# A change to a kernel

A Trainium2 kernel in raw Bass. Each change is traced through the code before it is run; then its result is given, and at the end why.

## The inputs

From the reference program:

~~~python
kernel_name = 'mk_perceiver_d2_seqx_r4_be23e5'
~~~

The reference program's inputs, by name, type and shape:

~~~text
x: float32 [32, 32, 256]
ctx_1024: float32 [32, 257, 256]
L0_xattn_w_q: float32 [256, 256]
L0_xattn_w_k: float32 [256, 256]
L0_xattn_w_v: float32 [256, 256]
L0_xattn_w_o: float32 [256, 256]
L0_xattn_b_o: float32 [256]
L0_attn_norm_w: float32 [256]
L0_attn_W_in: float32 [1024, 256]
L0_attn_conv_w: float32 [512, 1, 4]
L0_attn_conv_b: float32 [512]
L0_attn_W_x: float32 [192, 512]
L0_attn_W_dt: float32 [512, 64]
L0_attn_b_dt: float32 [512]
L0_attn_A_log: float32 [512, 64]
L0_attn_Dp: float32 [512]
L0_attn_W_out: float32 [256, 512]
L0_ffn_g1: float32 [256]
L0_ffn_g2: float32 [256]
L0_ffn_Wq: float32 [256, 256]
L0_ffn_Wkc: float32 [64, 256]
L0_ffn_Wvc: float32 [64, 256]
L0_ffn_Wo: float32 [256, 256]
L0_ffn_Wr: float32 [8, 256]
L0_ffn_expert_bias: float32 [8]
L0_ffn_sW1: float32 [256, 256]
L0_ffn_sW2: float32 [256, 256]
L0_ffn_sW3: float32 [256, 256]
L0_ffn_eW1: float32 [8, 256, 256]
L0_ffn_eW2: float32 [8, 256, 256]
L0_ffn_eW3: float32 [8, 256, 256]
L1_attn_Wq: float32 [256, 256]
L1_attn_Wk: float32 [256, 256]
L1_attn_Wv: float32 [256, 256]
L1_attn_conv_q: float32 [256, 4]
L1_attn_conv_k: float32 [256, 4]
L1_attn_conv_v: float32 [256, 4]
L1_attn_W_init: float32 [1, 16, 16, 16]
L1_attn_ln_gamma: float32 [16]
L1_attn_ln_beta: float32 [16]
L1_attn_Wg: float32 [256, 256]
L1_attn_Wo: float32 [256, 256]
L1_ffn_gate_w: float32 [256, 8]
L1_ffn_gate_b: float32 [8]
L1_ffn_w1: float32 [8, 256, 512]
L1_ffn_b1: float32 [8, 512]
L1_ffn_w2: float32 [8, 512, 256]
L1_ffn_b2: float32 [8, 256]
~~~

## The kernel

This version passes the check below. Parts that the changes do not touch are left out, as marked.

~~~python
from contextlib import ExitStack
import concourse.bass as bass
import numpy as np
from concourse import mybir
ALU = mybir.AluOpType
ACT = mybir.ActivationFunctionType
AX = mybir.AxisListType
F32 = mybir.dt.float32
BF16 = mybir.dt.bfloat16
U32 = mybir.dt.uint32
P = 128
B = 32
L = 32
T = B * L
D = 256
DC = D // P
HALF = 512
NH = T // HALF
TT = T // P
SK = 257
XH = 16
DK = D // XH
HPC = P // DK
DI = 512
IC = DI // P
NS = 64
KW = 4
E = 8
FH = 512
BIG = 1e30
NORMS = [(0, "xn", 2), (1, "mn", 2), (1, "mr", 0), (2, "fn", 2), (2, "fr", 0), (2, "f2", 0), (3, "dn", 2),
         (4, "tn", 2), (5, "gn", 2)]
# ... lines 33 to 43 stand in the diff
        self.nc, self.ctx, self.made, self.base = nc, ctx, {}, {}
        self.count = {}
        for stage, n, means in NORMS:
            if stage >= first:
                for kind, events in (("in", 1), ("mean", means), ("xc", means), ("sq", NH), ("var", NH), ("sd", NH), ("rec", NH), ("bc", NH),
                                     ("out", NH if means else NH * DC)):
                    self.add(f"{n}_{kind}", f"norm_{kind}", events)
        for stage, n, groups, a, d in DENSE:
# ... lines 52 to 58 stand in the diff
        total = self.count.get(shared, 0)
        self.base[name] = (shared, total)
        self.count[shared] = total + events
    def __getitem__(self, name):
        name = self.base.get(name, (name, 0))[0]
        if name not in self.made:
            self.made[name] = self.ctx.enter_context(self.nc.semaphore(name))
        return self.made[name]
    def at(self, name, n):
        return self[name], self.base.get(name, (name, 0))[1] + n
class Chain:
    def __init__(self, eng, sem):
        self.eng, self.sem, self.n = eng, sem, 0
    def link(self, ins):
        self.n += 1
        ins.then_inc(self.sem, 1)
        self.eng.wait_ge(self.sem, self.n)
# ... lines 76 to 80 left out
def build(nc, A, out, first=0, last=5):
    ctx = ExitStack()
    with ctx:
        S = Sems(nc, ctx, first)
        ar = ctx.enter_context(nc.sbuf_tensor("arena", [P, 51 * 1024], F32))
        ps = ctx.enter_context(nc.psum_tensor("ps", [P, 8, HALF], F32))
        vlast = nc.dram_tensor("vlast", (B, D), F32, kind="Internal").ap()
        dist = nc.dram_tensor("dist", (TT, P, SK), F32, kind="Internal").ap()
        def view(off, *shape):
            n = int(np.prod(shape))
            v = ar[:, off:off + n]
            if len(shape) == 1:
                return v
            names = "abcd"[:len(shape)]
            return v.rearrange(f"p ({' '.join(names)}) -> p {' '.join(names)}", **dict(zip(names, shape)))
        def bview(off, *shape):
            n = int(np.prod(shape))
            v = ar[:, off:off + (n + 1) // 2].bitcast(BF16)
            if len(shape) == 1:
                return v
            names = "abcd"[:len(shape)]
            return v.rearrange(f"p ({' '.join(names)}) -> p {' '.join(names)}", **dict(zip(names, shape)))
        K = 1024
        xT = view(0, DC, T)
        CONST = 44 * K
        EXTRA = 46 * K + 64
        ident = view(CONST, P)
        mean_w = view(CONST + 128, P)
        hmask = view(CONST + 256, HPC)
        ones = view(CONST + 264, 32)
        eps = view(CONST + 424, 4)
        identb = bview(CONST + 428, P)
# ... lines 113 to 117 left out
        def load(sp, name, *pairs, shared=None):
            if shared:
                S.add(name, shared, 16 * len(pairs))
            for dst, src in pairs:
                sp.dma_start(dst, src).then_inc(S[name], 16)
# ... lines 123 to 125 left out
        def dense_pe(pe, name, groups, owners, banks):
            nb = len(banks)
            for g, (rows, pairs) in enumerate(groups):
# ... lines 129 to 131 left out
                for k, (lhsT, rhs) in enumerate(pairs):
                    dst = ps[0:rows, banks[g % nb], 0:rhs.shape[-1]]
                    last_mm = nc.tensor.matmul(dst, lhsT, rhs, start=(k == 0), stop=(k == len(pairs) - 1))
# ... lines 135 to 137 left out
        def norm_pe(pe, name, src, sq, rms=False):
            if not rms:
                pe.wait_ge(*S.at(f"{name}_in", 1))
                for h in range(NH):
                    for c in range(DC):
                        mm = nc.tensor.matmul(ps[:, h, :], mean_w, half(src, c, h), start=(c == 0), stop=(c == 1))
# ... lines 144 to 152 left out
            for h in range(NH):
                pe.wait_ge(*S.at(f"{name}_rec", h + 1))
                for t in range(4 * h, 4 * h + 4):
                    mm = nc.tensor.transpose(ps[:, 2 + h, (t % 4) * P:(t % 4 + 1) * P],
                                             n_r[:, t:t + 1].broadcast_to([P, P]), ident)
                mm.then_inc(S[f"{name}_bc"], 1)
        def norm_act(act, name, src, sq, eps_n, rms=False):
            for h in range(NH):
# ... lines 161 to 164 left out
                nc.scalar.activation(sq[:, :, h * HALF:(h + 1) * HALF], src[:, :, h * HALF:(h + 1) * HALF],
# ... lines 166 to 170 left out
        def norm_dve(ch, name, src, xc, dst, rms=False, gain=None):
            dve = ch.eng
            if not rms:
                for h in range(NH):
                    dve.wait_ge(*S.at(f"{name}_mean", h + 1))
                    sl = slice(h * HALF, (h + 1) * HALF)
                    nc.vector.tensor_tensor(xc[:, :, sl], src[:, :, sl],
# ... lines 178 to 183 left out
            for h in range(NH):
                dve.wait_ge(*S.at(f"{name}_bc", h + 1))
                sl = slice(h * HALF, (h + 1) * HALF)
                if gain is None:
                    nc.vector.tensor_tensor(dst[:, :, sl], xc[:, :, sl],
                                            ps[:, 2 + h:3 + h, :].broadcast_to([P, DC, HALF]),
                                            ALU.mult).then_inc(S[f"{name}_out"], 1)
                else:
                    for c in range(DC):
                        nc.vector.scalar_tensor_tensor(out=dst[:, c, sl], in0=xc[:, c, sl],
                                                       scalar=gain[:, c:c + 1], in1=ps[:, 2 + h, :],
                                                       op0=ALU.mult, op1=ALU.mult).then_inc(S[f"{name}_out"], 1)
            dve.wait_ge(*S.at(f"{name}_out", NH if gain is None else NH * DC))
        x0 = dict(
            wq=view(20 * K, DC, D), wk=view(20 * K + 512, DC, D), wv=view(21 * K, DC, D), wo=view(21 * K + 512, DC, D),
            bo=view(22 * K, DC),
            slope=bview(22 * K + 16, 4, P), pos=bview(22 * K + 16 + 256, SK + 1),
            cl=view(37 * K, DC, B), vl=view(37 * K + 64, D),
            slope32=view(36 * K, 4, P), pos32=view(36 * K + 512, SK),
            dmask=view(22 * K + 512, HALF),
            ctx=[view(23 * K + 520 * j, DC, SK) for j in range(2)],
            kT=[view(25 * K + 520 * j, DC, SK) for j in range(2)],
            v=[view(27 * K + 512 * j, 2, D) for j in range(2)],
            v2=[view(28 * K + 256 * j, D) for j in range(2)],
            qb=[view(28 * K + 512 + 512 * j, HALF) for j in range(2)],
            p=[view(30 * K + 1040 * j, 4, SK) for j in range(2)],
# ... lines 210 to 214 left out
        def x_load(sp):
            load(sp, "ld_const", (ident, A["c_ident"]), (mean_w, A["c_mean"]), (hmask, A["c_hmask"]),
                 (ones, A["c_ones"]), (eps, A["c_eps"]),
                 (iota8, A["c_iota8"]), (xT, A["x"]))
        def x_loads(sp):
            load(sp, "ld_x", (x0["wq"], A["L0_xattn_w_q"]), (x0["wk"], A["L0_xattn_w_k"]),
                 (x0["wv"], A["L0_xattn_w_v"]), (x0["wo"], A["L0_xattn_w_o"]), (x0["bo"], A["L0_xattn_b_o"]), (x0["cl"], A["ctx_lastT"]),
                 (x0["slope32"][0:6], A["c_slope"]), (x0["pos32"][0:6], A["c_pos"]), (x0["dmask"], A["c_dmask"]), shared="loads")
            def ctx_load(b, j):
                sp.dma_start(x0["ctx"][j], A["ctxT"][:, :, bass.ds(b * SK, SK)]).then_inc(S[f"x_ctx{j}"], 16)
            def v2_load(b, j):
                sp.dma_start(x0["v2"][j][0:1], vlast[bass.ds(b, 1), :]).then_inc(S[f"x_v2{j}"], 16)
# ... lines 227 to 239 left out
        def x_pe(pe):
# ... lines 241 to 248 left out
                mm = nc.tensor.matmul(ps[0:B, 0, 0:D], x0["cl"][:, k, :], x0["wv"][:, k, :], start=(k == 0), stop=(k == 1))
            mm.then_inc(S["x_vl"], 1)
            def proj(b, j, i):
# ... lines 252 to 255 left out
                pe.wait_ge(*S.at(f"x_ctx{j}", 16 * (i + 1)))
# ... lines 257 to 266 left out
            def scores(b, j):
                pe.wait_ge(S["x_kev"], b + 1)
                pe.wait_ge(S["x_qblk"], 2 * b + 2)
# ... lines 270 to 277 left out
            def tail(b, j, i, vev):
                pe.wait_ge(S["x_norm"], b + 1)
                pe.wait_ge(S["x_vev"], vev)
                for t in range(3):
                    rows = min(P, SK - t * P)
# ... lines 283 to 317 left out
        def x_act(act):
            act.wait_ge(S["ld_const"], dma_n["ld_const"])
            norm_act(act, "xn", Xn, Xo, 0)
            def keys(b, j):
                act.wait_ge(S["x_k"], b + 1)
                nc.scalar.copy(x0["kT"][j], ps[:, 4:6, 0:SK]).then_inc(S["x_kev"], 1)
# ... lines 324 to 329 left out
            def turned(b):
                act.wait_ge(S["x_pt"], 3 * b + 1)
                act.wait_ge(S["x_or"], b + 1)
                nc.scalar.copy(x0["pT"][:, 0, :], ps[:, 4, :]).then_inc(S["x_pt0ev"], 1)
                act.wait_ge(S["x_pt"], 3 * b + 3)
                nc.scalar.copy(x0["pT2"][0:1, :], ps[0:1, 6, :]).then_inc(S["x_pt2ev"], 1)
# ... lines 336 to 349 left out
        def x_dve(ch):
# ... lines 351 to 360 left out
            nc.vector.tensor_copy(x0["vl"][0:B], ps[0:B, 0, 0:D]).then_inc(S["x_vlast"], 1)
            nc.vector.tensor_copy(x0["slope"][0:6], x0["slope32"][0:6]).then_inc(S["x_alibi"], 1)
            nc.vector.tensor_copy(x0["pos"][0:6, 0:SK], x0["pos32"][0:6]).then_inc(S["x_alibi"], 1)
# ... lines 364 to 366 left out
            def maxima(b, j):
                dve.wait_ge(S["x_s"], b + 1)
                nc.vector.tensor_reduce(x0["st"][j][:, 2, :], ps[:, 0:4, 0:SK], AX.X, ALU.max).then_inc(S["x_mx0"], 1)
# ... lines 370 to 372 left out
            def sums(b, j):
                dve.wait_ge(S["x_exp"], 4 * b + 4)
                nc.vector.reciprocal(x0["st"][j][:, 2, :], x0["st"][j][:, 1, :]).then_inc(S["x_rec"], 1)
            def outs(b):
# ... lines 377 to 381 left out
                nc.vector.tensor_reduce(Xo[:, :, bass.ds(b * L, L)],
                                        x0["om"].rearrange("p (c h q) -> p c q h", c=DC, h=HPC),
                                        AX.X, ALU.add).then_inc(S["x_or"], 1)
# ... lines 385 to 408 left out
        def x_pool(pool):
            pool.wait_ge(S["ld_const"], dma_n["ld_const"])
            pool.wait_ge(*S.at("xq_ev_d", 4))
            def qblk(b, j):
                if not isinstance(b, int) or b >= 2:
                    pool.wait_ge(S["x_s"], b - 1)
                for c in range(DC):
                    nc.gpsimd.tensor_tensor(
                        x0["qb"][j][:, c * 256:(c + 1) * 256].rearrange("p (h q) -> p h q", h=HPC),
                        Xq[:, c, bass.ds(b * L, L)].unsqueeze(1).broadcast_to([P, HPC, L]),
                        hmask.unsqueeze(2).broadcast_to([P, HPC, L]), ALU.mult).then_inc(S["x_qblk"], 1)
            def normed(b, j):
                pool.wait_ge(S["x_rec"], b + 1)
                nc.gpsimd.tensor_tensor(x0["p"][j], x0["p"][j],
                                        x0["st"][j][:, 2, :].unsqueeze(2).broadcast_to([P, 4, SK]),
                                        ALU.mult).then_inc(S["x_norm"], 1)
# ... lines 425 to 538 left out
        def m_act(act):
# ... lines 540 to 577 left out
            def c_copy(nn, par):
# ... lines 579 to 581 left out
                nc.scalar.copy(m_cb[:, par, :], ps[:, 6 + par, :]).then_inc(S["m_cc"], 1)
            def decay(w, slot, cp, n, h):
                if not isinstance(w, int) or w >= 4:
                    act.wait_ge(S["m_hs"], w - 3)
                for cc in range(2):
                    c = 2 * cp + cc
                    nc.scalar.activation(
                        m_da[:, slot, cc * HALF:(cc + 1) * HALF].rearrange("p (b t) -> p b t", t=L)[:, :, 1:L],
                        half(m_delta, c, h).rearrange("p (b t) -> p b t", t=L)[:, :, 1:L], ACT.Exp,
                        scale=m_a[:, c, bass.ds(n, 1)]).then_inc(S["m_dec"], 1)
# ... lines 592 to 607 left out
        def m_dve(ch):
# ... lines 609 to 626 left out
            for h in range(NH):
# ... lines 628 to 633 left out
                nc.vector.scalar_tensor_tensor(out=p, in0=p, scalar=LOG1P[0], in1=e,
                                               op0=ALU.add, op1=ALU.mult).then_inc(S["m_log"], 1)
# ... lines 636 to 645 left out
            def scans(w, n0):
                for cp in range(2):
# ... lines 648 to 650 left out
                    nc.vector.tensor_tensor_scan(m_h[:, sl, :], m_da[:, sl, :], m_h[:, sl, :], 0.0,
                                                 ALU.mult, ALU.add).then_inc(S["m_hs"], 1)
            for h in range(NH):
# ... lines 654 to 663 left out
                for c in range(IC):
                    nc.vector.scalar_tensor_tensor(out=half(m_xm, c, h), in0=half(m_u, c, h),
                                                   scalar=m_dp[:, c:c + 1], in1=ps[:, c, :],
                                                   op0=ALU.mult, op1=ALU.add).then_inc(S["my_ev"], 1)
# ... lines 668 to 672 left out
        def m_pool(pool):
            pool.wait_ge(*S.at("mn_out", 2))
            nc.gpsimd.tensor_tensor(xT, xT, U[1], ALU.add).then_inc(S["m_res"], 1)
            nc.gpsimd.memset(m_da.rearrange("p a t -> p (a t)"), 0.0).then_inc(S["m_ready"], 1)
            for h in range(NH):
# ... lines 678 to 681 left out
                nc.gpsimd.tensor_tensor(m_delta[:, :, sl], m_delta[:, :, sl], m_p[:, :, sl],
                                        ALU.add).then_inc(S["m_delta"], 1)
# ... lines 684 to 727 left out
        def route_dve(ch, n, R, renorm):
# ... lines 729 to 760 left out
            v.tensor_tensor(R["e1"], R["e1"], R["e2"], ALU.add).then_inc(S[n + "_cm"], 1)
            dve.wait_ge(S[n + "_cT"], 1)
            ln(v.tensor_copy(R["cT"][0:E, :], ps[0:E, 5:7, :].rearrange("p a b -> p (a b)")))
        def route_parts(ch, n, R):
            rest, part = R["cT"], R["part"]
# ... lines 766 to 774 left out
        def route_pool(pool, n, R, stage_in):
            pool.wait_ge(*S.at(stage_in, 1))
            nc.gpsimd.memset(R["part"].rearrange("p k t -> p (k t)"), 0.0).then_inc(S[n + "_zero"], 1)
# ... lines 778 to 798 left out
        def f_load(sp):
# ... lines 800 to 803 left out
            sp.dma_start(f_w13[1], A["L0_ffn_sW13"]).then_inc(S["fe_wt1"], 16)
            sp.dma_start(f_w2[1], A["L0_ffn_sW2"]).then_inc(S["fe_wt1"], 16)
# ... lines 806 to 817 left out
        def f_pe(pe):
# ... lines 819 to 844 left out
            def turn(t):
                pe.wait_ge(S["f_norm"], t + 1)
                for hd in range(4):
                    mm = nc.tensor.transpose(ps[:, 4 + t % 2, hd * P:(hd + 1) * P], f_S[t % 2][:, hd, :], ident)
                mm.then_inc(S["f_pt"], 1)
                pe.wait_ge(S["f_ptev"], t + 1)
                if t >= 2:
                    pe.wait_ge(S["f_oev"], 2 * t - 2)
                nc.tensor.matmul(ps[:, 6 + t % 2, :], f_v[:, t, :], f_pT[t % 2], start=True,
                                 stop=True).then_inc(S["f_pv"], 1)
            pe.wait_ge(S["f_vev"], 2)
            sc(0)
            for t in range(TT):
                if t + 1 < TT:
                    sc(t + 1)
                turn(t)
# ... lines 861 to 866 left out
            def up(v, h, j, e):
                for f in range(2):
                    for part in range(2):
                        if not isinstance(v, int) or v or f:
                            pe.wait_ge(S[("fe_sa", "fe_sb")[part]], 2 * v + f)
                        for k in range(DC):
                            mm = nc.tensor.matmul(ps[:, 4 + part, :],
                                                  f_w13[j][:, k, part * D + f * P:part * D + (f + 1) * P],
                                                  half(U[2], k, h), start=(k == 0), stop=(k == 1))
                        mm.then_inc(S["fe_ab"], 1)
                    if f == 0 and e is not None:
                        if not isinstance(v, int) or v >= 2:
# ... lines 879 to 889 left out
            up(0, 0, 1, None)
            up(1, 1, 1, None)
            down(0, 0, 1, True, False)
            def expert_pair(i, first_pair):
                for j in range(2):
                    v = 4 * i + 2 + 2 * j
                    pe.wait_ge(*S.at(f"fe_wt{j}", 32 * i + 32 + 32 * j))
                    up(v, 0, j, 2 * i + j)
                    down(v - 1, 1, 1 - j, first_pair and j == 0, False)
                    up(v + 1, 1, j, 2 * i + j)
                    down(v, 0, j, False, False)
            expert_pair(0, True)
            with pe.Fori(1, E // 2) as i:
                expert_pair(i, False)
            down(2 * E + 1, 1, 1, False, True)
        def f_act(act):
# ... lines 906 to 908 left out
            for n in range(2):
                act.wait_ge(S["f_v"], n + 1)
                nc.scalar.copy(f_v[:, 4 * n:4 * n + 4, :].rearrange("p a b -> p (a b)"), ps[:, 6 + n, :])\
                    .then_inc(S["f_vev"], 1)
            for t in range(TT + 1):
# ... lines 914 to 919 left out
                if t >= 1:
# ... lines 921 to 923 left out
                    nc.scalar.copy(f_pT[(t - 1) % 2], ps[:, 4 + (t - 1) % 2, :]).then_inc(S["f_ptev"], 1)
# ... lines 925 to 927 left out
            def gate(r, f):
                act.wait_ge(S["fe_ab"], 2 * r + 1)
                if not isinstance(r, int) or r >= 2:
# ... lines 931 to 934 left out
            with act.Fori(1, E + 1) as i:
                for r in range(4):
                    gate(4 * i + r, r % 2)
        def f_dve(ch):
            dve = ch.eng
            norm_dve(ch, "fn", xT, U[1], U[1])
# ... lines 941 to 943 left out
            for g in range(6):
                dve.wait_ge(*S.at("fq_mm", g + 1))
                dst = half(f_q, g // 2, g % 2) if g < 4 else f_k[:, (g - 4) * HALF:(g - 3) * HALF]
                nc.vector.tensor_scalar(dst, ps[:, g, :], 0.125 if g < 4 else 1.0, None,
                                        ALU.mult).then_inc(S["fq_ev_d"], 1)
            def soft(t):
# ... lines 950 to 953 left out
                nc.vector.tensor_tensor(f_S[t % 2].rearrange("p (o c) k -> p o c k", o=2),
                                        ps[:, 2 * (t % 2):2 * (t % 2) + 2, 0:2 * P].rearrange("p o (c k) -> p o c k", c=2),
                                        f_neg.unsqueeze(1).unsqueeze(1).broadcast_to([P, 2, 2, P]), ALU.add).then_inc(S["f_sm"], 1)
                dve.wait_ge(S["f_sm"], t + 1)
                ch.link(nc.vector.tensor_reduce(st[:, 2, :], f_S[t % 2], AX.X, ALU.max))
# ... lines 959 to 968 left out
            for g in range(4):
                m, h = g // 2, g % 2
                dve.wait_ge(*S.at("fw_mm", g + 1))
                ch.link(nc.vector.tensor_tensor(half(U[1], m, h), half(U[1], m, h),
                                                ps[:, (0, 1, 6, 7)[g], :], ALU.add))
# ... lines 974 to 977 left out
            def product(v, r, h, f, e):
# ... lines 979 to 982 left out
                if not isinstance(v, int) or v >= 2:
                    dve.wait_ge(S["fe_w2"], v - 1)
                if e:
                    dve.wait_ge(S["fe_c"], v - 1)
                    ins = nc.vector.tensor_tensor(f_h[h][:, f, :], f_sb, ps[:, 6 + h, :], ALU.mult)
# ... lines 988 to 994 left out
            with dve.Fori(1, E + 1) as i:
# ... lines 996 to 1000 left out
            for g in range(4):
                ch.link(nc.vector.tensor_tensor(half(xT, g // 2, g % 2), half(xT, g // 2, g % 2),
                                                ps[:, g, :], ALU.add))
        def heads_out(dve, t):
            dve.wait_ge(S["f_pv"], t + 1)
            for o in range(2):
                r = slice(64 * o, 64 * o + 64)
                nc.vector.tensor_copy(f_o[r, :, t * P:(t + 1) * P],
                                      ps[r, 6 + t % 2, :].rearrange("p (o c q) -> p o c q", c=2, o=2)[:, o, :, :])\
                    .then_inc(S["f_oev"], 1)
        def f_pool(pool):
            route_pool(pool, "fr", f_R, "fn_in")
            for t in range(TT):
                pool.wait_ge(S["f_rec"], t + 1)
                nc.gpsimd.tensor_tensor(f_S[t % 2], f_S[t % 2],
                                        f_st[t % 2][:, 2, :].unsqueeze(2).broadcast_to([P, 4, P]),
                                        ALU.mult).then_inc(S["f_norm"], 1)
            pool.wait_ge(*S.at("f2_in", 1))
            nc.gpsimd.tensor_tensor(xT, xT, U[1], ALU.add).then_inc(S["f_res"], 1)
        IP = SK + 1
# ... lines 1021 to 1080 stand in the diff
            for g in range(TT):
                for k in range(DC):
                    mm = nc.tensor.matmul(ps[:, 4, g:g + 1], U[2][:, k, g * P:(g + 1) * P], ones[:, 0:1],
                                          start=(k == 0), stop=(k == 1))
# ... lines 1085 to 1102 stand in the diff
                for j in range(2):
                    tile(2 * i + j, j, i)
            for n in range(L):
                pe.wait_ge(S["d_v"], n + 1)
                j = L - 1 - n
                for t, rows in enumerate(ROWS):
                    mm = nc.tensor.transpose(
                        ps[0:rows, t, :].bitcast(BF16)[:, j * B:(j + 1) * B],
# ... lines 1111 to 1160 stand in the diff
            nc.vector.tensor_scalar(d_m2, U[1], -2.0, None, ALU.mult).then_inc(S["d_m2"], 1)
# ... lines 1162 to 1168 stand in the diff
                                        ALU.max).then_inc(S["d_clip"], 1)
            clip(0, 0)
            clip(1, 1)
# ... lines 1172 to 1236 stand in the diff
            with pool.Fori(1, TT // 2) as i:
                for j in range(2):
                    slot(2 * i + j, j)
        t_raw = [U[2], U[3], U[4]]
        t_g = U[5]
        t_x = [U[6], U[7], U[8]]
        t_sq = [U[9], U[10]]
        t_v = view(22 * K, TT, D)
        t_o = view(24 * K, TT, D)
        t_osq = view(18 * K, TT, D)
        t_qm = [view(26 * K + 2048 * j, DC, HPC, P) for j in range(2)]
        t_S = [view(30 * K + 2048 * j, XH, P) for j in range(2)]
        t_w = [view(34 * K + 512 * n, DC, D) for n in range(5)]
# ... lines 1250 to 1254 left out
        t_rep = view(39 * K, 2, TT, D)
        t_st = view(37 * K + 544, 2, TT * XH)
        def t_load(sp):
            sp.wait_ge(*S.at("tn_in", 1))
            load(sp, "ld_t", *((t_w[n], A["L1_attn_W" + x]) for n, x in enumerate("qkvgo")), (t_cw, A["L1_attn_conv"]),
                 (t_W0, A["L1_attn_W_init"]), (t_tril, A["c_tril"]),
                 (t_gam, A["L1_attn_ln_gamma"]), (t_bet, A["L1_attn_ln_beta"]), shared="loads")
        def t_pe(pe):
            norm_pe(pe, "tn", xT, U[2])
# ... lines 1264 to 1276 left out
            for g in range(8):
# ... lines 1278 to 1280 left out
                for t in range(4 * h, 4 * h + 4):
                    mm = nc.tensor.transpose(ps[:, g % 4, (t % 4) * P:(t % 4 + 1) * P],
                                             t_rep[:, n, t, c * P:(c + 1) * P], ident)
                mm.then_inc(S["t_nrm"], 1)
            pe.wait_ge(S["t_silu"], 6)
            for t in range(TT):
                for c in range(DC):
                    o = (t % 2) * D + c * P
                    mm = nc.tensor.transpose(ps[:, 4 + (t // 2 + 1) % 4, o:o + P], t_x[2][:, c, t * P:(t + 1) * P], ident)
# ... lines 1290 to 1318 left out
            for t in range(TT):
                for c in range(DC):
                    mm = nc.tensor.transpose(ps[:, 2 * c + t // 4, (t % 4) * P:(t % 4 + 1) * P],
                                             t_o[:, t, c * P:(c + 1) * P], ident)
# ... lines 1323 to 1326 left out
        def t_act(act):
            norm_act(act, "tn", U[1], U[2], 0)
            for g in range(16):
                n, m, h = g // 4, (g // 2) % 2, g % 2
                act.wait_ge(*S.at("tp_mm", g + 1))
                dst = (t_raw + [t_g])[n]
                nc.scalar.copy(half(dst, m, h), ps[:, g % 8, :]).then_inc(S["tp_ev_a"], 1)
# ... lines 1334 to 1343 left out
            for n in range(4):
                act.wait_ge(S["t_vT"], n + 1)
                nc.scalar.copy(t_v[:, 2 * n:2 * n + 2, :].rearrange("p a b -> p (a b)"), ps[:, 4 + (n + 1) % 4, :])\
                    .then_inc(S["t_vev"], 1)
            for t in range(TT):
                act.wait_ge(S["t_om"], t + 1)
                nc.scalar.copy(t_o[:, t, :], ps[:, 4 + t % 2, 0:D]).then_inc(S["t_oev"], 1)
# ... lines 1351 to 1355 left out
        def t_dve(ch):
            dve, ln = ch.eng, ch.link
            v = nc.vector
            norm_dve(ch, "tn", xT, U[1], U[1])
            dve.wait_ge(*S.at("ld_t", dma_n["ld_t"]))
            for n in range(6):
# ... lines 1362 to 1364 left out
                x3, y3 = (z.rearrange("p (b t) -> p b t", t=L) for z in (x, y))
                ln(v.scalar_tensor_tensor(out=y, in0=x, scalar=t_cw[:, w, c, KW - 1:KW], in1=x,
                                          op0=ALU.mult, op1=ALU.add))
                for s in range(1, KW):
                    ins = v.scalar_tensor_tensor(out=y3[:, :, s:], in0=x3[:, :, :L - s],
                                                 scalar=t_cw[:, w, c, KW - 1 - s:KW - s], in1=y3[:, :, s:],
                                                 op0=ALU.mult, op1=ALU.add)
# ... lines 1372 to 1396 left out
            ln(v.tensor_reduce(t_st[:, 0, :], o4, AX.X, ALU.add))
# ... lines 1398 to 1400 left out
            v.tensor_reduce(t_st[:, 0, :], q4, AX.X, ALU.add).then_inc(S["t_var"], 1)
# ... lines 1402 to 1405 left out
            v.tensor_tensor(o4, o4, t_bet.unsqueeze(1).broadcast_to([P, G, DK]), ALU.add).then_inc(S["t_ln"], 1)
# ... lines 1407 to 1443 left out
        def g_pe(pe):
# ... lines 1445 to 1448 left out
            def up(v, h, j, e):
# ... lines 1450 to 1537 left out
        def _(sp):
# ... lines 1539 to 1542 left out
            sp.dma_start(out, xT).then_inc(S["stored"], 16)
# ... lines 1544 to 1664 left out
~~~

## The check

Each version is built for the chip and then run in the instruction-level simulator with its race detector on. The run must end, and the outputs must be finite and agree with the reference within bounds. A version can fail by a data race, a semaphore race, a deadlock, NaN or inf, wrong values, a read of memory that it has not written, or a refusal by the build. The simulator fills memory that was never written with NaN and refuses most reads of bytes that still belong to an earlier tile. The race detector takes semaphore waits and drains, with what follows from them, as order. Queue order serves between TensorE's matmuls and transposes, except in the row-tile case below; on another engine it does not order a compute instruction's write after an earlier compute instruction's read, whatever the distance. It also counts as data races, when nothing orders them, two engines on one PSUM bank and 32-partition quadrant, reads included; two matmuls from different row tiles of one tiling mode into one bank and quadrant; and two Pool instructions in which different Q7 cores both read or both write the same 16 partitions, the cores being counted from each operand's start partition. A wait on an engine's compute instruction covers its earlier compute instructions. Most reads of SBUF or PSUM bytes last written under another tensor's name are refused, padding included.

## Change 1, to the kernel above

~~~diff
--- before.py
+++ after.py
@@ -33,11 +33,13 @@
 DENSE = [(0, "xq", 4, 0, 4), (0, "xw", 4, 0, 0), (1, "mi", 8, 0, 8), (1, "mc", 8, 8, 0),
          (1, "mx", 4, 4, 0), (1, "md", 8, 8, 0), (1, "mz", 8, 8, 0),
          (1, "mo", 4, 0, 0), (2, "fq", 6, 0, 6), (2, "fw", 4, 0, 0), (4, "tp", 16, 16, 0), (4, "to", 4, 0, 0)]
-SLOTS = ([(0, f"slot_ctx{j}", f"x_ctx{j}", 16 * (B // 2)) for j in range(2)]
+SHARED = ([(0, f"slot_ctx{j}", f"x_ctx{j}", 16 * (B // 2)) for j in range(2)]
          + [(0, f"slot_row{j}", f"x_v2{j}", 16 * (B // 2)) for j in range(2)]
+         + [(0, "tile_qblk", "x_qblk", DC * B), (0, "tile_norm", "x_norm", B), (0, "tile_rec", "x_rec", B)]
          + [(2, f"slot_wt{j}", f"fe_wt{j}", 32 * (E // 2 + j)) for j in range(2)]
-         + [(3, f"slot_ctx{j}", f"d_ctx{j}", 16 * TT) for j in range(2)]
+         + [(3, f"slot_ctx{j}", f"d_ctx{j}", 16 * (TT // 2)) for j in range(2)]
          + [(3, f"slot_row{j}", f"d_out{j}", 16 * (TT // 2)) for j in range(2)]
+         + [(3, "tile_qblk", "d_ms", TT), (3, "tile_norm", "d_tm", TT), (3, "tile_rec", "d_add", TT)]
          + [(5, f"slot_wt{j}", f"ge_wt{j}", 48 * (E // 2)) for j in range(2)])
 class Sems:
     def __init__(self, nc, ctx, first):
@@ -52,7 +54,7 @@
             if stage >= first:
                 for kind, events in (("mm", groups), ("ev_a", a), ("ev_d", d)):
                     self.add(f"{n}_{kind}", f"dense_{kind}", events)
-        for stage, shared, n, events in SLOTS:
+        for stage, shared, n, events in SHARED:
             if stage >= first:
                 self.add(n, shared, events)
     def add(self, name, shared, events):
@@ -1021,60 +1023,53 @@
         d_m2 = U[3]
         d_xs = [view(34 * K + 256 * j, DC, P) for j in range(2)]
         SL = 4
-        d_ctx = [view(EXTRA + 520 * j, DC, SK) for j in range(SL)]
-        d_sq = [view(EXTRA + 2080 + 520 * j, DC, SK) for j in range(SL)]
+        d_ctx = [view(26 * K + 2080 * j, DC, SL * SK) for j in range(2)]
+        d_sq = [view(EXTRA + 2080 * j, DC, SL * SK) for j in range(2)]
+        d_ss = [view(31 * K + 1040 * j, SL * SK) for j in range(2)]
         d_dt = [view(39 * K + 260 * j, SK) for j in range(2)]
         d_bb = view(40 * K, TT)
         d_R = view(8 * K, L + 1, IP)
         d_D = view(17 * K, L, SK)
         d_t = view(25 * K + 256, L, SK)
         d_from = bview(34 * K, L, 2, IP)
-        d_up = bview(17 * K, L, IP)
+        d_up = bview(EXTRA, L, IP)
         d_V = bview(21 * K + 256, L, IP)
-        d_min = view(42 * K + 640, SK)
         d_E, d_VD = view(42 * K + 640, IP), view(33 * K + 300, 2, IP)
         d_M = view(8 * K, 3, B, L)
-        CT = 4
         RT = -(-SK // 3)
         ROWS = (RT, RT, SK - 2 * RT)
-        d_ct = [view(26 * K + 768 * j, 3, D) for j in range(CT)]
+        d_ct = [view(26 * K + 3072 * j, SL, 3, D) for j in range(2)]
+        d_ms = [view(12 * K + 384 * j, 3, P) for j in range(2)]
+        d_tm = [view(13 * K + 256 * j, D) for j in range(2)]
         def d_load(sp):
             sp.wait_ge(*S.at("dn_in", 1))
-            def ctx_load(b, j):
-                sp.dma_start(d_ctx[j], A["ctxT"][:, :, bass.ds(b * SK, SK)]).then_inc(S[f"d_ctx{j}"], 16)
+            def ctx_load(g, j):
+                sp.dma_start(d_ctx[j], A["ctxT"][:, :, bass.ds(g * (SL * SK), SL * SK)]).then_inc(S[f"d_ctx{j}"], 16)
             def keep(g, j):
                 sp.wait_ge(S["d_sqrt"], g + 1)
                 sp.dma_start(dist[bass.ds(g, 1)].rearrange("a p i -> (a p) i"), d_dt[j]).then_inc(S[f"d_out{j}"], 16)
-            for b in range(SL):
-                ctx_load(b, b)
-            def ahead(g, j):
-                for bi in range(SL):
-                    sp.wait_ge(S["d_ab"], SL * g + bi + 1)
-                    ctx_load(SL * g + SL + bi, bi)
-                if j is not None:
-                    keep(g - 1, j)
-            ahead(0, None)
-            ahead(1, 0)
-            with sp.Fori(1, TT // 2 - 1) as i:
-                ahead(2 * i, 1)
-                ahead(2 * i + 1, 0)
-            ahead(TT - 2, 1)
+            ctx_load(0, 0)
+            ctx_load(1, 1)
+            with sp.Fori(1, TT // 2) as i:
+                for j in range(2):
+                    sp.wait_ge(S["d_ab"], 2 * i + j - 1)
+                    ctx_load(2 * i + j, j)
+                    keep(2 * i + (j - 2), j)
             keep(TT - 2, 0)
             keep(TT - 1, 1)
             for j in range(2):
                 sp.wait_ge(*S.at(f"d_out{j}", 16 * TT // 2))
             sp.dma_start(d_D[0:B].rearrange("p j i -> p (j i)"),
                          dist.rearrange("g (s j) i -> (g s) (j i)", j=L)).then_inc(S["d_back"], 16)
-            def rows(b, j):
-                sp.dma_start(d_ct[j][0:RT], A["ctx_rows"][:, bass.ds(b, 1)].rearrange("p a t d -> p (a t) d"))\
-                    .then_inc(S[f"d_rows{j}"], 16)
-            sp.wait_ge(S["d_choice"], 3)
-            for j in range(CT):
-                rows(j, j)
-            with sp.Fori(1, B // CT) as i:
-                for j in range(CT):
-                    sp.wait_ge(S["d_exp"], CT * i + j - CT + 1)
-                    rows(CT * i + j, j)
+            def rows(g, j):
+                sp.dma_start(d_ct[j][0:RT], A["ctx_rows"][:, bass.ds(g * SL, SL)]).then_inc(S[f"d_rows{j}"], 16)
+            sp.wait_ge(S["d_choice"], 2 * L)
+            rows(0, 0)
+            rows(1, 1)
+            with sp.Fori(1, TT // 2) as i:
+                for j in range(2):
+                    sp.wait_ge(S["d_exp"], 2 * i + j - 1)
+                    rows(2 * i + j, j)
         def d_pe(pe):
             norm_pe(pe, "dn", xT, U[2])
             pe.wait_ge(S["d_tsq"], 1)
@@ -1085,18 +1080,19 @@
             mm.then_inc(S["d_bb"], 1)
             def tile(g, j, i):
                 pe.wait_ge(S["d_xs"], g + 1)
+                pe.wait_ge(*S.at(f"d_ctx{j}", 16 * i + 16))
                 if not isinstance(g, int) or g >= 2:
                     pe.wait_ge(S["d_clip"], g - 1)
-                for bi in range(4):
-                    b = 4 * g + bi
-                    pe.wait_ge(S["d_sq"], b + 1)
+                for bi in range(SL):
+                    own = slice(bi * SK, (bi + 1) * SK)
                     dst = ps[32 * bi:32 * bi + 32, j, 0:SK]
                     for k in range(DC):
-                        nc.tensor.matmul(dst, ones, d_sq[bi][:, k, :], start=(k == 0), stop=False)
-                    for k in range(DC):
-                        mm = nc.tensor.matmul(dst, d_xs[j][:, k, 32 * bi:32 * bi + 32], d_ctx[bi][:, k, :],
-                                              start=False, stop=(k == 1))
-                    mm.then_inc(S["d_ab"], 1)
+                        nc.tensor.matmul(dst, d_xs[j][:, k, 32 * bi:32 * bi + 32], d_ctx[j][:, k, own],
+                                         start=(k == 0), stop=False)
+                    if bi == 0:
+                        pe.wait_ge(S["d_ss"], g + 1)
+                    mm = nc.tensor.matmul(dst, ones, d_ss[j][:, own], start=False, stop=True)
+                mm.then_inc(S["d_ab"], 1)
             tile(0, 0, 0)
             tile(1, 1, 0)
             with pe.Fori(1, TT // 2) as i:
@@ -1111,50 +1107,77 @@
                         d_V[0:B, j, t * RT:t * RT + rows],
                         identb[0:B, 0:B])
                 mm.then_inc(S["d_vT"], 1)
-            pe.wait_ge(S["d_mev"], 3)
-            def expand(b, j, i):
+            def turn(g, j):
+                pe.wait_ge(*S.at("d_tm", g + 1))
+                if not isinstance(g, int) or g >= 2:
+                    pe.wait_ge(*S.at("d_add", g - 1))
+                for c in range(DC):
+                    mm = nc.tensor.transpose(ps[:, 6 + j, c * P:(c + 1) * P], d_tm[j][:, c * P:(c + 1) * P], ident)
+                mm.then_inc(S["d_tr"], 1)
+            def expand(g, j, i):
+                pe.wait_ge(*S.at("d_ms", g + 1))
                 pe.wait_ge(S[f"d_rows{j}"], 16 * i + 16)
-                if not isinstance(b, int) or b >= 2:
-                    pe.wait_ge(S["d_add"], b - 1)
-                for c in range(DC):
+                if not isinstance(g, int) or g >= 2:
+                    pe.wait_ge(*S.at("d_tm", g - 1))
+                for bi in range(SL):
                     for t, rows in enumerate(ROWS):
-                        mm = nc.tensor.matmul(ps[:, 4 + j % 2, c * L:(c + 1) * L],
-                                              d_ct[j][0:rows, t, c * P:(c + 1) * P],
-                                              d_M[0:rows, t, bass.ds(b, 1), :].rearrange("p a j -> p (a j)"),
+                        mm = nc.tensor.matmul(ps[32 * bi:32 * bi + 32, 4 + j, 0:D],
+                                              d_ms[j][0:rows, t, 32 * bi:32 * bi + 32], d_ct[j][0:rows, bi, t, :],
                                               start=(t == 0), stop=(t == 2))
                 mm.then_inc(S["d_exp"], 1)
-            for j in range(CT):
-                expand(j, j, 0)
-            with pe.Fori(1, B // CT) as i:
-                for j in range(CT):
-                    expand(CT * i + j, j, i)
+            expand(0, 0, 0)
+            expand(1, 1, 0)
+            turn(0, 0)
+            with pe.Fori(1, TT // 2) as i:
+                for j in range(2):
+                    expand(2 * i + j, j, i)
+                    turn(2 * i + (j - 1), 1 - j)
+            turn(TT - 1, 1)
         def d_act(act):
             norm_act(act, "dn", U[1], U[2], 0)
             act.wait_ge(*S.at("dn_out", 2))
             nc.scalar.activation(U[2], U[1], ACT.Square).then_inc(S["d_tsq"], 1)
-            def squares(b, j, g):
-                act.wait_ge(*S.at(f"d_ctx{j}", 16 * g + 16))
-                if not isinstance(b, int) or b >= SL:
-                    act.wait_ge(S["d_ab"], b - SL + 1)
+            def squares(g, j, i):
+                act.wait_ge(*S.at(f"d_ctx{j}", 16 * i + 16))
+                if not isinstance(g, int) or g >= 2:
+                    act.wait_ge(S["d_ss"], g - 1)
                 nc.scalar.activation(d_sq[j], d_ctx[j], ACT.Square).then_inc(S["d_sq"], 1)
             def root(g, j):
                 act.wait_ge(S["d_clip"], g + 1)
                 nc.scalar.activation(d_dt[j], d_dt[j], ACT.Sqrt).then_inc(S["d_sqrt"], 1)
-            def tile(g):
-                for bi in range(SL):
-                    squares(SL * g + bi, bi, g)
-            tile(0)
-            tile(1)
+            squares(0, 0, 0)
+            squares(1, 1, 0)
             root(0, 0)
             with act.Fori(1, TT // 2) as i:
                 for j in range(2):
-                    tile(2 * i + j)
-                    root(2 * i + j - 1, 1 - j)
+                    squares(2 * i + j, j, i)
+                    root(2 * i + (j - 1), 1 - j)
             root(TT - 1, 1)
             act.wait_ge(S["d_vT"], L)
             for t, rows in enumerate(ROWS):
                 nc.scalar.copy(d_M[0:rows, t].rearrange("p b j -> p j b"),
                                ps[0:rows, t, :].bitcast(BF16).rearrange("p (j b) -> p j b", j=L)).then_inc(S["d_mev"], 1)
+            act.wait_ge(S["d_mev"], 3)
+            def path(g, j):
+                nc.scalar.copy(d_ms[j][0:RT].rearrange("p t (b q) -> p t b q", q=L),
+                               d_M[0:RT, :, bass.ds(g * SL, SL), :]).then_inc(S["d_ms"], 1)
+            def evict(g, j):
+                act.wait_ge(S["d_exp"], g + 1)
+                if not isinstance(g, int) or g >= 2:
+                    act.wait_ge(S["d_tr"], g - 1)
+                nc.scalar.copy(d_tm[j], ps[:, 4 + j, 0:D]).then_inc(S["d_tm"], 1)
+            path(0, 0)
+            path(1, 1)
+            evict(0, 0)
+            path(2, 0)
+            evict(1, 1)
+            path(3, 1)
+            with act.Fori(1, TT // 2 - 1) as i:
+                for j in range(2):
+                    evict(2 * i + j, j)
+                    path(2 * i + j + 2, j)
+            evict(TT - 2, 0)
+            evict(TT - 1, 1)
         def d_dve(ch):
             dve = ch.eng
             norm_dve(ch, "dn", xT, U[1], U[1])
@@ -1162,7 +1185,7 @@
             dve.wait_ge(S["d_bb"], 1)
             ch.link(nc.vector.tensor_copy(d_bb, ps[:, 4, 0:TT]))
             def clip(g, j):
-                dve.wait_ge(S["d_ab"], 4 * g + 4)
+                dve.wait_ge(S["d_ab"], g + 1)
                 if not isinstance(g, int) or g >= 2:
                     dve.wait_ge(*S.at(f"d_out{j}", 8 * (g - j)))
                 nc.vector.tensor_scalar(d_dt[j], ps[:, j, 0:SK], d_bb[:, bass.ds(g, 1)], 0.0, ALU.add,
@@ -1172,65 +1195,84 @@
             with dve.Fori(1, TT // 2) as i:
                 for j in range(2):
                     clip(2 * i + j, j)
-            R = d_R[0:B]
+            R, least = d_R[0:B], d_t[0:B]
+            lf, dg, up = d_from[0:B, :, 0], d_from[0:B, :, 1], d_up[0:B]
+            E_, VD = d_E[0:B], d_VD[0:B]
             ch.link(nc.vector.memset(R[:, 0, :], BIG))
             ch.link(nc.vector.memset(R[:, 0, 0:1], 0.0))
             ch.link(nc.vector.memset(R[:, 1:L + 1, 0:1], BIG))
-            dve.wait_ge(S["d_back"], 16)
-            with dve.Fori(0, L) as j:
-                prev = R[:, bass.ds(j, 1), :].rearrange("p a i -> p (a i)")
-                cur = R[:, bass.ds(j + 1, 1), :].rearrange("p a i -> p (a i)")
-                nc.vector.tensor_tensor(d_min[0:B], prev[:, 1:IP], prev[:, 0:SK], ALU.min).then_inc(S["d_fwd"], 1)
-                dve.wait_ge(S["d_fwd"], 2 * j + 1)
-                nc.vector.tensor_tensor_scan(cur[:, 1:IP], d_min[0:B],
-                                             d_D[0:B, bass.ds(j, 1), :].rearrange("p a i -> p (a i)"), BIG,
-                                             ALU.min, ALU.add).then_inc(S["d_fwd"], 1)
-                dve.wait_ge(S["d_fwd"], 2 * j + 2)
-            cd, cu, cl = R[:, 0:L, 0:SK], R[:, 1:L + 1, 0:SK], R[:, 0:L, 1:IP]
-            t = d_t[0:B]
-            lf, dg, up = d_from[0:B, :, 0], d_from[0:B, :, 1], d_up[0:B]
-            ch.link(nc.vector.tensor_tensor(t, cd, cu, ALU.min))
-            nc.vector.tensor_tensor(lf[:, :, IP - 1:0:-1], cl, t, ALU.is_lt).then_inc(S["d_choice"], 1)
-            dve.wait_ge(S["d_choice"], 1)
-            ch.link(nc.vector.tensor_tensor(t, cl, cu, ALU.min))
-            nc.vector.tensor_tensor(dg[:, :, IP - 1:0:-1], cd, t, ALU.is_le).then_inc(S["d_choice"], 1)
-            dve.wait_ge(S["d_choice"], 2)
             ch.link(nc.vector.memset(up[:, :, 0:1], 0.0))
-            nc.vector.scalar_tensor_tensor(out=up[:, :, 1:IP], in0=lf[:, :, 1:IP], scalar=0.0, in1=dg[:, :, 1:IP],
-                                           op0=ALU.is_equal, op1=ALU.is_gt).then_inc(S["d_choice"], 1)
-            E_, VD = d_E[0:B], d_VD[0:B]
             ch.link(nc.vector.memset(E_, 0.0))
             ch.link(nc.vector.memset(VD[:, 1, 0:1], 0.0))
             ch.link(nc.vector.memset(E_[:, 0:1], 1.0))
-            dve.wait_ge(S["d_choice"], 3)
-            with dve.Fori(0, L) as n:
-                j = (L - 1) - n
-                def col(x):
-                    return x[:, bass.ds(j, 1), :].rearrange("p a i -> p (a i)")
-                v = col(d_V[0:B])
-                nc.vector.tensor_tensor_scan(v[:, 0:SK], col(up)[:, 0:SK], E_[:, 0:SK], 0.0,
+            dve.wait_ge(S["d_back"], 16)
+            def choice(j, part):
+                if j < 0:
+                    return
+                dve.wait_ge(S["d_least"], j + 1)
+                dst, src = ((up, R[:, j + 1, 0:SK]), (dg, R[:, j, 0:SK]))[part]
+                nc.vector.tensor_tensor(dst[:, j, IP - 1:0:-1], src, least[:, j, :], ALU.is_le).then_inc(S["d_choice"], 1)
+            def least_of(j):
+                nc.vector.tensor_tensor(least[:, j, :], least[:, j, :], R[:, j + 1, 0:SK], ALU.min).then_inc(S["d_least"], 1)
+            for j in range(L):
+                prev, cur = R[:, j, :], R[:, j + 1, :]
+                nc.vector.tensor_tensor(least[:, j, :], prev[:, 1:IP], prev[:, 0:SK], ALU.min).then_inc(S["d_fwd"], 1)
+                if j:
+                    least_of(j - 1)
+                choice(j - 2, 0)
+                dve.wait_ge(S["d_fwd"], 2 * j + 1)
+                nc.vector.tensor_tensor_scan(cur[:, 1:IP], least[:, j, :], d_D[0:B, j, :], BIG,
+                                             ALU.min, ALU.add).then_inc(S["d_fwd"], 1)
+                choice(j - 2, 1)
+                dve.wait_ge(S["d_fwd"], 2 * j + 2)
+            least_of(L - 1)
+            for j in range(L - 2, L):
+                for part in range(2):
+                    choice(j, part)
+            dve.wait_ge(S["d_choice"], 2 * L)
+            ch.link(nc.vector.memset(d_M[64:96, 2].rearrange("p b j -> p (b j)"), 0.0))
+            def sort_left(j):
+                nc.vector.scalar_tensor_tensor(out=lf[:, j, 1:IP], in0=dg[:, j, 1:IP], scalar=0.0, in1=up[:, j, 1:IP],
+                                               op0=ALU.is_equal, op1=ALU.is_gt).then_inc(S["d_sort"], 1)
+            def sort_up(j):
+                dve.wait_ge(S["d_sort"], 2 * (L - 1 - j) + 1)
+                nc.vector.tensor_tensor(up[:, j, 1:IP], up[:, j, 1:IP], dg[:, j, 1:IP],
+                                        ALU.is_gt).then_inc(S["d_sort"], 1)
+            sort_left(L - 1)
+            sort_up(L - 1)
+            for n in range(L):
+                j = L - 1 - n
+                dve.wait_ge(S["d_sort"], 2 * n + 2)
+                v = d_V[0:B, j, :]
+                nc.vector.tensor_tensor_scan(v[:, 0:SK], up[:, j, 0:SK], E_[:, 0:SK], 0.0,
                                              ALU.mult, ALU.add).then_inc(S["d_v"], 1)
+                if j:
+                    sort_left(j - 1)
                 dve.wait_ge(S["d_v"], n + 1)
                 nc.vector.tensor_tensor(VD[:, :, 1:IP], v[:, 0:SK].unsqueeze(1).broadcast_to([B, 2, SK]),
-                                        d_from[0:B, bass.ds(j, 1), :, 1:IP].rearrange("p a s i -> p (a s) i"),
+                                        d_from[0:B, j, :, 1:IP],
                                         ALU.mult).then_inc(S["d_bw"], 1)
+                if j:
+                    sort_up(j - 1)
                 dve.wait_ge(S["d_bw"], 2 * n + 1)
                 nc.vector.tensor_tensor(E_[:, 0:SK], VD[:, 0, 1:IP], VD[:, 1, 0:SK], ALU.add).then_inc(S["d_bw"], 1)
                 dve.wait_ge(S["d_bw"], 2 * n + 2)
-            def add(b, j):
-                dve.wait_ge(S["d_exp"], b + 1)
-                dst = xT[:, :, bass.ds(b * L, L)]
-                nc.vector.tensor_tensor(dst, dst, ps[:, 4 + j, 0:DC * L].rearrange("p (c j) -> p c j", c=DC),
+            def add(g, j):
+                dve.wait_ge(S["d_tr"], g + 1)
+                dst = xT[:, :, bass.ds(g * P, P)]
+                nc.vector.tensor_tensor(dst, dst, ps[:, 6 + j, 0:D].rearrange("p (c j) -> p c j", c=DC),
                                         ALU.add).then_inc(S["d_add"], 1)
-            with dve.Fori(0, B // 2) as i:
+            with dve.Fori(0, TT // 2) as i:
                 for j in range(2):
                     add(2 * i + j, j)
-            dve.wait_ge(S["d_add"], B)
+            dve.wait_ge(*S.at("d_add", TT))
         def d_pool(pool):
             def slot(g, j):
                 if not isinstance(g, int) or g >= 2:
-                    pool.wait_ge(S["d_ab"], 4 * g - 4)
+                    pool.wait_ge(S["d_ab"], g - 1)
                 nc.gpsimd.tensor_copy(d_xs[j], d_m2[:, :, bass.ds(g * P, P)]).then_inc(S["d_xs"], 1)
+                pool.wait_ge(S["d_sq"], g + 1)
+                nc.gpsimd.tensor_tensor(d_ss[j], d_sq[j][:, 0, :], d_sq[j][:, 1, :], ALU.add).then_inc(S["d_ss"], 1)
             pool.wait_ge(S["d_m2"], 1)
             slot(0, 0)
             slot(1, 1)
~~~

### Trace

1. Hunks, in diff order.
- SLOTS becomes SHARED. `x_qblk`/`d_ms`, `x_norm`/`d_tm` and `x_rec`/`d_add` share semaphores; `d_ctx{j}` counts 16*(TT//2).
- Layout: d_ctx at 26K, d_sq at EXTRA, new d_ss at 31K, d_up at EXTRA, d_ct in two slots, new d_ms at 12K and d_tm at 13K; d_min goes.
- d_load: four batches per context or rows DMA, two slots.
- d_pe: `tile` uses d_ss and one d_ab per tile; `expand` writes four quadrants of bank 4+j; new `turn` transposes into bank 6+j.
- d_act: squares per tile; new `path` and `evict`.
- d_dve: forward and backward loops unrolled with d_least, d_choice and d_sort; memset of d_M rows 64:96; `add` per tile.
- d_pool: `slot` also forms d_ss.

2. Shared counts. x_qblk is incremented DC=2 times per b, 64 in all, equal to DC*B. x_norm and x_rec come once per b, 32 each. Stage 0 entries get base 0, so the raw `S["x_rec"]` waits stay right. Every new wait on d_ms, d_tm and d_add goes through `S.at`, so it asks for 64+n or 32+n. Could a stage-0 increment meet one? All of them precede stage 3 by the chain of stages. d_ctx{j} has four loads per slot, 64, as declared; x_ctx's base of 256 is added.

3. Addresses in words.
- d_ctx is 2056 long: 26624..28680 and 28704..30760. d_ss: 31744..32772 and 32784..33812. d_VD: 34092..34608. d_xs starts at 34816. No overlap.
- d_sq ends at 47168+2080+2056 = 51304; the arena ends at 52224.
- d_up is 4128 words, 47168..51296, over d_sq. d_t is 25856..34080, over d_ctx and d_ss.
- d_V ends at 25888, 32 words into d_t. d_ct: 26624..32768. d_M 8192..11264, d_ms 12288..13056 and d_tm 13312..13824 lie in d_R (8192..16706).
Each overlap needs an order, tested below.

4. Distance tiles. g=0: SP loads slot 0; ACT squares it, d_sq=1; Pool waits `S["d_sq"], g + 1` and writes d_ss[0]; PE waits xs, ctx and ss, then d_ab=1. g=2: SP waits d_ab>=1 before reloading d_ctx[0]. Could ACT still be reading it? Tile 0 needed d_ss 1, hence d_sq 1, so ACT was done. ACT rewrites d_sq[0] after d_ss>=1, Pool rewrites d_xs[0] and d_ss[0] after d_ab>=1, and PE rewrites bank 0 after d_clip>=1. g=7: SP waits d_ab>=6, the last reader of slot 1. All reuses close.

5. Deadlock here? SP at i=1: load 2, keep 0, wait d_ab 2, load 3, keep 1 (needs d_sqrt 2). ACT reaches root(1) after squares(2), whose load is already issued. clip(2) waits d_out0 at 8*2=16, given by keep(0). At i=3 SP issues keep(4) and keep(5), then keep(6) and keep(7); the total of 64 per slot equals 16*TT/2. No cycle.

6. Tile arithmetic. Quadrant bi of bank j gets start on k=0, then k=1, then `nc.tensor.matmul(dst, ones, d_ss[j][:, own], start=False, stop=True)`. The Trainium skill (PSUM page) says `first_mm` clears bits only over the bank and the quadrants written, so the four groups do not erase each other. The sum is -2x.c plus |c|^2, as before. All use 128 contraction rows, so no second row tile occurs.

7. Early memsets. `memset(up[:, :, 0:1], 0.0)` now precedes the d_back wait and lands on d_sq. Is Pool still reading? The last clip waited d_ab>=8, and tile 7 waited d_ss>=8, so Pool's last read is over. E_ at 43648 and VD column 0 at 34350 lie outside d_dt, d_xs and d_ss. Writes to d_from over d_dt come after d_back, which follows both d_out waits. Writes to d_t over d_ctx and d_ss follow the same waits.

8. Forward loop. j=0: least[0], wait d_fwd 1, scan R[1], wait 2. j=1: least[1], then least_of(0) rewrites least[0]; its scan reader ended at d_fwd 2. j=2: least_of(1) and choice(0,0), which waits d_least 1; after the scan, choice(0,1). After j=31: least_of(31) makes d_least 32; choices 30 and 31 wait for 31 and 32. d_choice ends at 64 = 2*L.
Is the tie rule kept? Old: diagonal if cd<=both, left if cl<both, else up. New: dg = cd<=least, up_le = cu<=least, lf = not dg and not up_le, up = up_le and not dg. With cl==cu<cd both choose up; with a tie including cd both choose diagonal. Equal.

9. Backward loop. sort_up(31) waits d_sort 1, so sort_left's read of up is complete before the overwrite. At n=0 the scan waits d_sort 2; sort_left(30) gives 3, sort_up(30) waits 3 and gives 4; n=1 waits 4. At n=31 d_sort 64 is awaited and was reached. VD waits d_v n+1 and the E_ write waits d_bw 2n+1. The d_V write over d_D and over the head of d_t follows d_choice>=64, which covers the earlier scans and choices.

10. Row 85 of d_M. RT=86 and ROWS=(86,86,85), yet `path` reads d_M[0:RT] for all three t. Partition 85 at t=2 is written by `memset(d_M[64:96, 2]...)`, linked before the first d_v; ACT's d_mev copies wait d_vT>=L, which depends on d_v. The memset starts at 64 and spans 32, a whole quadrant. R uses partitions 0..31 only, so it does not touch the R data.

11. Expansion. d_ct is loaded after d_choice>=64, when the d_t readers are done. expand(g) gives out[32*bi+l, d] from d_ms [rows,32] and d_ct [rows,256]; 86 and 85 rows both need the full row tile. `evict` copies [128,256] and `turn` makes two 128-column transposes in one bank; `add` takes tokens g*128 on, with token = 32b+l. Layout agrees.
Reuse: path(2,0) follows evict(0,0), which waited d_exp 1; evict(2) waits d_tr 1; expand(2) waits d_tm 1; turn(2) waits d_add 1; rows(2) waits d_exp 1. ACT's loop gives evict 2..5 and path 4..7, then evict 6 and 7. PE's i=3 gives expand 6, turn 5, expand 7, turn 6, then turn 7. Counts all reach 8.

12. Bank conflicts. PE and ACT alternate on banks 4/5, PE and DVE on 6/7, each guarded above. Bank 4's d_bb copy precedes the clips that PE waited for. turn(1) inside the loop waits d_add at base+0, already met and harmless, since bank 7 is unused in this stage until then.

13. First context load. It now lands at 26K after `dn_in` only. The lines that increment dn_in and place the f buffers are left out. The final f adds on DVE depend on the last `down` on PE, which consumes the expert buffers, so nothing printed shows a live reader there.

14. Weighing. No printed fault remains. The riskiest new access is the early up memset over d_sq, closed by `pe.wait_ge(S["d_ss"], g + 1)` ahead of the d_ab that the last clip awaited. What remains is the unseen f layout under 26K, and changed fp32 rounding in distances that could flip a near tie. The forecast is a pass.

Verdict before the run: it passes the check (chance of passing: 85 in 100).

### Result

The version passed the check.

## Why change 1 passed

A near version failed with a data race:

~~~text
RaceCondition: Single-core race (core 0)
WRITE(arena) without proper synchronization with prior op READ(arena) which is PE instruction #3279, but this WRITE is only synchronized with PE instructions through #3278.
Prior Instruction I-4402 :  PE Matmult wait:S[d_rows0]>=16 out=[dt.float32@ps_set+2048:[[4096, 32], [1, 256]]] in=[dt.float32@arena_set+26624:[[52224, 86], [1, 256]], dt.float32@arena_set+12288:[[52224, 86], [1, 32]]] start_tensor_calc=True stop_tensor_calc=False tile_size=(128, 32) tile_position=(0, 0) 
[cut]
~~~

From that version to this one (the hunks that bear on the fault; 3 others are left out):

~~~diff
--- before.py
+++ after.py
@@ -36,5 +36,5 @@
 SHARED = ([(0, f"slot_ctx{j}", f"x_ctx{j}", 16 * (B // 2)) for j in range(2)]
          + [(0, f"slot_row{j}", f"x_v2{j}", 16 * (B // 2)) for j in range(2)]
-         + [(0, f"tile_{n}", f"x_{n}", B) for n in ("qblk", "norm", "rec")]
+         + [(0, "tile_qblk", "x_qblk", DC * B), (0, "tile_norm", "x_norm", B), (0, "tile_rec", "x_rec", B)]
          + [(2, f"slot_wt{j}", f"fe_wt{j}", 32 * (E // 2 + j)) for j in range(2)]
          + [(3, f"slot_ctx{j}", f"d_ctx{j}", 16 * (TT // 2)) for j in range(2)]
~~~

The change most easily breaks where stage 3 takes over stage 0 semaphores. `qblk` executes its `then_inc(S["x_qblk"], 1)` for each `c in range(DC)`, so 32 batches leave 64. The passing line `(0, "tile_qblk", "x_qblk", DC * B)` gives `d_ms` base 64, and `S.at("d_ms", g + 1)` waits for 65 to 72.

The near version declared B for all three names, so `d_ms` had base 32. Its waits, 33 to 40, were already met by the 64. `norm` and `rec` come once per batch, so 32 was right for them.

The message's prior read is a matmul into word 2048 of PSUM (bank 4), waiting on `d_rows0`>=16, with operands at 26624 (`d_ct[0]`) and 12288 (`d_ms[0]`, [86, 32]). That is the first matmul of `expand(0, 0)`. The writer is not printed. It is likely ACT's `path(0, 0)`, which is ordered with PE only through `d_vT`. That fits an order reaching #3278 and missing #3279.

The rule comes from the code: `at` adds the base, and `add` builds that base from declared counts. The message supplies the race. The three other hunks between the versions are not printed here; they are listed as not bearing on the fault.

On a chip. No chip run of this version is shown, and a pass in the simulator leaves that open.

The trace in hindsight. The forecast was right. Step 2 decided it: it counted two `x_qblk` increments per batch, 64 in all, and matched them to `DC*B`. Step 11 relied on that base without repeating it. Step 14 ranked the early `up` memset as riskiest, while the near run failed on `d_ms`, which step 2 had closed.

Recounted address ends, loop trips and semaphore totals agree. Step 13 rested on left-out lines (the f buffers and the `dn_in` increment). The pass settles, for the checker, that doubt and step 14's worry about a flipped near tie on the tested inputs.

To carry over. When a later stage reuses a semaphore through a declared base, count the earlier stage's actual increments, inner loops included. A base that is too low lets the later waits pass before their producer has run.
